# A change to a kernel

A Trainium2 kernel in Tile for eight cores. Each change is traced through the code before it is run; then its result is given, and at the end why.

## The inputs

From the reference program:

~~~python
kernel_name = 'mk_adj_resnorm_d1_adj_r2_ecdd06'
_drawn_inputs = setup_float32
def setup_float32(seed: int=0):
    np.random.seed(seed)
    _w = jnp.asarray
    def _rec_inputs():
        import jax
        import jax.numpy as jnp
        _gk = jax.random.key(0)
        x = 7.22e-05 + 1 * jax.random.normal(jax.random.fold_in(_gk, 1), (4096, 512), jnp.float32)
        _w = (1.0 + jnp.arange(4096, dtype=jnp.float32)) ** (-0.5)
        _w = _w / _w.mean()
        _pij = jnp.clip(0.000488281 * _w[:, None] * _w[None, :], 0.0, 1.0)
        _a = jax.random.uniform(jax.random.fold_in(_gk, 2), (4096, 4096)) < _pij
        _af = _a.astype(jnp.float32)
        adj = _af
        return (x, adj)
    x, adj = _rec_inputs()
    def _L0_gnn_setup():
        import jax, jax.numpy as jnp
        import numpy as np
        N = 4096
        D = 512
        key = jax.random.key(0)
        ks = jax.random.split(key, 13)
        w_scale = 1.0 / np.sqrt(D)
        inp = {'query': jax.random.normal(ks[0], (N, D), dtype=jnp.float32), 'key': jax.random.normal(ks[1], (N, D), dtype=jnp.float32), 'value': jax.random.normal(ks[2], (N, D), dtype=jnp.float32), 'adj_matrix': jax.random.randint(ks[3], (N, N), 0, 2).astype(jnp.float32), 'Wq': jax.random.normal(ks[4], (D, D), dtype=jnp.float32) * w_scale, 'bq': jax.random.normal(ks[5], (D,), dtype=jnp.float32) * 0.01, 'Wk': jax.random.normal(ks[6], (D, D), dtype=jnp.float32) * w_scale, 'bk': jax.random.normal(ks[7], (D,), dtype=jnp.float32) * 0.01, 'Wv': jax.random.normal(ks[8], (D, D), dtype=jnp.float32) * w_scale, 'bv': jax.random.normal(ks[9], (D,), dtype=jnp.float32) * 0.01, 'Wm': jax.random.normal(ks[10], (D, D), dtype=jnp.float32) * w_scale, 'bm': jax.random.normal(ks[11], (D,), dtype=jnp.float32) * 0.01}
        return inp
    _L0_gnn_all = _L0_gnn_setup()
    _L0_gnn_in = {k: v for k, v in _L0_gnn_all.items() if k in ('key', 'value', 'Wq', 'bq', 'Wk', 'bk', 'Wv', 'bv', 'Wm', 'bm')}
    del _L0_gnn_all
    return {'x': x, 'adj': adj, 'L0_gnn_key': _L0_gnn_in['key'], 'L0_gnn_value': _L0_gnn_in['value'], 'L0_gnn_Wq': _L0_gnn_in['Wq'], 'L0_gnn_bq': _L0_gnn_in['bq'], 'L0_gnn_Wk': _L0_gnn_in['Wk'], 'L0_gnn_bk': _L0_gnn_in['bk'], 'L0_gnn_Wv': _L0_gnn_in['Wv'], 'L0_gnn_bv': _L0_gnn_in['bv'], 'L0_gnn_Wm': _L0_gnn_in['Wm'], 'L0_gnn_bm': _L0_gnn_in['bm']}
def setup_float32(seed=0):
    import zlib
    import numpy as np
    out = dict(_drawn_inputs(seed))
    spreads = {}
    factors = {'L0_gnn_bq': 61.364, 'L0_gnn_bk': 64.0, 'L0_gnn_bv': 6.99, 'L0_gnn_bm': 6.509}
    for name, (base, spread) in spreads.items():
        noise = np.random.default_rng([zlib.crc32(name.encode()), seed]).standard_normal(out[name].shape)
        drawn = base * np.exp(spread * noise) if base else spread * noise
        out[name] = jnp.asarray(drawn.astype(out[name].dtype))
    for name, factor in factors.items():
        out[name] = (out[name] * factor).astype(out[name].dtype)
    return out
def setup_inputs():
    return {k: jnp.asarray(v).astype(jnp.bfloat16) for k, v in setup_float32(0).items()}
~~~

## The kernel

This version passes the check below.

~~~python
import concourse.bass as bass
import concourse.tile as tile
from concourse import mybir
from concourse.masks import make_identity
BF = mybir.dt.bfloat16
F32 = mybir.dt.float32
ACT = mybir.ActivationFunctionType
ALU = mybir.AluOpType
ENG = mybir.EngineType
N_CORES = 8
PEN = 1.0e9
NEG_SCALE = -1.0 / 64.0
def input_shard_spec():
    r = ("core_a", "core_b", "hbm")
    return {
        "x": (r, None),
        "adj": (r, None),
        "L0_gnn_Wk": (None, r),
        "L0_gnn_Wm": (r, None),
        "L0_gnn_bm": (r,),
    }
def kernel(tc: tile.TileContext, ins: dict, outs: list) -> None:
    nc = tc.nc
    out = outs[0]
    groups = [list(range(N_CORES))]
    x, adj = ins["x"], ins["adj"]
    key, value = ins["L0_gnn_key"], ins["L0_gnn_value"]
    def after(a, b):
        tc.add_manual_dep(
            a.ins, b.ins.name,
            mybir.DependencyInfo(mybir.DependencyClass.Sync, mybir.DependencyReason.DATA),
            reason="issue order")
    with tc.sbuf_pool(name="cst", bufs=1) as cst, tc.sbuf_pool(
        name="big", bufs=1
    ) as big, tc.sbuf_pool(name="wk2", bufs=2) as wk2, tc.sbuf_pool(
        name="wkt", bufs=8
    ) as wkt, tc.psum_pool(
        name="psS", bufs=2
    ) as psS, tc.psum_pool(name="psT", bufs=2) as psT, tc.psum_pool(
        name="psO", bufs=2
    ) as psO, tc.manual_schedule(engines={ENG.PE, ENG.SP, ENG.Activation}):
        def bcast(dst, src, stream, repeat="R p f -> S p R f"):
            with tc.collective(replica_groups=groups, shared_outs=[dst], sems=1, stream=stream) as cc:
                inc = cc.remote_dma_broadcast_einops(dst, src, remote_sem=cc.sems[0], repeat=repeat)
                cc.wait_inc(cc.sems[0], inc, acquire=[dst])
        def pTb():
            return psT.tile([128, 8, 128], BF, name="pTb")
        def pO():
            return psO.tile([128, 512], F32, name="pO")
        wq = cst.tile([128, 4, 512], BF, name="wq", tag="wq")
        wk = cst.tile([128, 4, 65], BF, name="wk")
        wv = cst.tile([128, 4, 512], BF, name="wv")
        wm = cst.tile([64, 512], BF, name="wm")
        x_sb = cst.tile([128, 4, 512], BF, name="x_sb")
        key_sb = cst.tile([128, 4, 512], BF, name="key_sb", tag="key")
        val_sb = cst.tile([128, 4, 512], BF, name="val_sb")
        bq = cst.tile([128, 4], BF, name="bq")
        bv = cst.tile([128, 4], BF, name="bv")
        bm = cst.tile([1, 64], BF, name="bm")
        adj_sb = [big.tile([128, 4096], BF, name=f"adj{i}") for i in range(4)]
        nc.scalar.dma_start(out=wq[:], in_=ins["L0_gnn_Wq"].rearrange("(p k) d -> p k d", k=4))
        nc.sync.dma_start(out=wk[:, :, 0:64], in_=ins["L0_gnn_Wk"].rearrange("(p k) d -> p k d", k=4))
        nc.scalar.dma_start(out=wk[:, :, 64:65], in_=ins["L0_gnn_bk"].rearrange("(p k o) -> p k o", k=4, o=1))
        pid = nc.sync.partition_id()
        nc.sync.dma_start(out=key_sb[:], in_=key.rearrange("(c r p) d -> r p c d", r=8, p=128)[bass.ds(pid, 1)].rearrange("o p c d -> (o p) c d"))
        nc.sync.dma_start(out=x_sb[:], in_=x.rearrange("(b p) d -> p b d", p=128))
        nc.scalar.dma_start(out=bq[:], in_=ins["L0_gnn_bq"].rearrange("(p k) -> p k", k=4))
        ident = cst.tile([128, 128], BF, name="ident")
        make_identity(nc, ident[:])
        warm = wk2.tile([128, 1024], BF, name="warm", tag="ab")
        nc.vector.memset(warm[:], 0.0)
        wsm = cst.tile([128, 1], F32, name="wsm")
        nc.scalar.activation(wsm[:], warm[:, 0:1], ACT.Exp)
        one1 = cst.tile([1, 128], BF, name="one1")
        nc.vector.memset(one1[:], 1.0)
        mhalf = cst.tile([128, 1], F32, name="mhalf")
        nc.vector.memset(mhalf[:], -0.5)
        A_mine = cst.tile([128, 5, 64], BF, name="A_mine")
        nc.vector.memset(A_mine[:, 4, :], 0.0)
        W2_mine = cst.tile([128, 5, 64], BF, name="W2_mine")
        nc.vector.memset(W2_mine[:, 4, :], 0.0)
        A_all = cst.tile([128, 5, 8, 64], BF, name="A_all")
        W2_all = cst.tile([128, 8, 5, 64], BF, name="W2_all")
        pw_ = psS.tile([128, 1024], F32, name="pwarm", tag="pS")
        def keep_warm(n):
            for _ in range(n):
                nc.tensor.matmul(pw_[:, 0:512], lhsT=warm[:, 0:128], rhs=warm[:, 0:512], start=True, stop=True)
        keep_warm(8)
        u = cst.tile([128, 4], BF, name="u")
        pa = pO()
        pav = pa[:, 0:260].rearrange("p (a f) -> p a f", a=4)
        for a in range(4):
            for k in range(4):
                nc.tensor.matmul(pav[:, a, :], lhsT=wq[:, k, a * 128:(a + 1) * 128], rhs=wk[:, k, :], start=k == 0, stop=k == 3)
        for k in range(4):
            nc.tensor.matmul(pa[0:1, 260:324], lhsT=bq[:, k:k + 1], rhs=wk[:, k, 0:64], start=k == 0, stop=k == 3)
        eA = nc.vector.tensor_copy(A_mine[:, 0:4, :], pav[:, :, 0:64])
        nc.vector.tensor_copy(A_mine[0:1, 4, :], pa[0:1, 260:324])
        nc.vector.tensor_copy(u[:].rearrange("p (a o) -> p a o", o=1), pav[:, :, 64:65])
        bcast(A_all[:], A_mine[:], "A", "R p a f -> S p a R f")
        kT_all = [big.tile([128, 8, 4, 128], BF, name=f"kT{c}") for c in range(4)]
        v_all = [big.tile([128, 8, 512], BF, name=f"v{c}") for c in range(4)]
        kTm = [cst.tile([128, 4, 128], BF, name=f"kTm{c}") for c in range(4)]
        def key_bcast(c):
            bcast(kT_all[c][:].rearrange("p r a b -> p r (a b)"), kTm[c][:].rearrange("p a b -> p (a b)"), f"k{c}")
        def key_T(cc):
            p = pTb()
            for j, c in enumerate(cc):
                for d in range(4):
                    nc.tensor.transpose(p[:, j * 4 + d, :], key_sb[:, c, d * 128:(d + 1) * 128], ident[:])
            r = []
            for j, c in enumerate(cc):
                if c < 2:
                    r.append(nc.vector.tensor_copy(kTm[c][:], p[:, j * 4:(j + 1) * 4, :]))
                else:
                    r.append(nc.scalar.activation(kTm[c][:], p[:, j * 4:(j + 1) * 4, :], ACT.Copy))
            return r
        def adj_load(c, gate, nts=(0, 1)):
            for nt in nts:
                d = nc.sync.dma_start(out=adj_sb[nt][:, c * 1024:(c + 1) * 1024], in_=adj[nt * 128:(nt + 1) * 128, c * 1024:(c + 1) * 1024])
                if gate is not None:
                    after(d, gate)
        keep_warm(4)
        eK0 = key_T([0])[0]
        keep_warm(5)
        key_bcast(0)
        adj_load(0, eK0)
        xT = [wk2.tile([128, 2, 512], BF, name="xT", tag="PT") for _ in range(2)]
        for hh in range(2):
            p = pTb()
            for d in range(2):
                for b in range(4):
                    nc.tensor.transpose(p[:, d * 4 + b, :], x_sb[:, b, (2 * hh + d) * 128:(2 * hh + d + 1) * 128], ident[:])
            if hh == 0:
                nc.vector.tensor_copy(xT[hh][:].rearrange("p a b -> p (a b)"), p[:].rearrange("p a b -> p (a b)"))
            else:
                nc.scalar.activation(xT[hh][:].rearrange("p a b -> p (a b)"), p[:].rearrange("p a b -> p (a b)"), ACT.Copy)
        keep_warm(2)
        eK1 = key_T([1])[0]
        key_bcast(1)
        adj_load(1, eK1)
        nc.sync.dma_start(out=wm[:], in_=ins["L0_gnn_Wm"][:, :])
        nc.sync.dma_start(out=bv[:], in_=ins["L0_gnn_bv"].rearrange("(p k) -> p k", k=4))
        nc.sync.dma_start(out=bm[:], in_=ins["L0_gnn_bm"][None, :])
        nc.sync.dma_start(out=wv[:], in_=ins["L0_gnn_Wv"].rearrange("(p k) d -> p k d", k=4))
        dval = nc.sync.dma_start(out=val_sb[:], in_=value.rearrange("(c r p) d -> r p c d", r=8, p=128)[bass.ds(pid, 1)].rearrange("o p c d -> (o p) c d"))
        c_sb = cst.tile([128, 4], F32, name="c_sb")
        g0 = cst.tile([128, 4], F32, name="g0")
        pc = pO()
        for nt in range(4):
            for a in range(4):
                nc.tensor.matmul(pc[:, nt:nt + 1], lhsT=xT[a // 2][:, a % 2, nt * 128:(nt + 1) * 128], rhs=u[:, a:a + 1], start=a == 0, stop=False)
            for k in range(4):
                nc.tensor.matmul(pc[:, nt:nt + 1], lhsT=bq[:, k:k + 1].to_broadcast([128, 128]), rhs=wk[:, k, 64:65], start=False, stop=k == 3)
        nc.vector.tensor_scalar(c_sb[:], pc[:, 0:4], NEG_SCALE, None, op0=ALU.mult)
        keep_warm(2)
        pg = pO()
        for g in range(4):
            nc.tensor.matmul(pg[:, g:g + 1], lhsT=A_all[0:1, 4, 2 * g:2 * g + 2, :].rearrange("p r f -> p (r f)"), rhs=one1[0:1, 0:1], start=True, stop=True)
        nc.vector.tensor_scalar(g0[:], pg[:, 0:4], NEG_SCALE, None, op0=ALU.mult)
        GT = [cst.tile([128, 4, 256], BF, name=f"GT{h}") for h in range(2)]
        def G_step(h):
            for g in range(4):
                p = pO() if g < 2 else psT.tile([128, 512], F32, name="pG", tag="pTb")
                for a in range(4):
                    nc.tensor.matmul(p[:, 0:256], lhsT=A_all[:, a, 2 * g:2 * g + 2, :].rearrange("p r f -> p (r f)"),
                                     rhs=xT[a // 2][:, a % 2, h * 256:(h + 1) * 256], start=a == 0, stop=a == 3)
                nc.scalar.activation(GT[h][:, g, :], p[:, 0:256], ACT.Identity, bias=g0[:, g:g + 1], scale=NEG_SCALE)
        wmT = cst.tile([128, 4, 64], BF, name="wmT")
        valT = cst.tile([128, 4, 4, 128], BF, name="valT", tag="wq")
        v_mine = cst.tile([128, 4, 512], BF, name="v_mine", tag="key")
        def wm_T():
            p = pTb()
            for k in range(4):
                nc.tensor.transpose(p[:, k, 0:64], wm[:, k::4], ident[0:64, 0:64])
            nc.scalar.activation(wmT[:], p[:, 0:4, 0:64], ACT.Copy)
        def w2_prep():
            pw = pO()
            pwv = pw[:, 0:256].rearrange("p (a f) -> p a f", a=4)
            for d in range(4):
                for k in range(4):
                    nc.tensor.matmul(pwv[:, d, :], lhsT=wv[:, k, d * 128:(d + 1) * 128], rhs=wmT[:, k, :], start=k == 0, stop=k == 3)
            for k in range(4):
                nc.tensor.matmul(pw[0:1, 256:320], lhsT=bv[:, k:k + 1], rhs=wmT[:, k, :], start=k == 0, stop=False)
            nc.tensor.matmul(pw[0:1, 256:320], lhsT=one1[0:1, 0:1], rhs=bm[:], start=False, stop=True)
            nc.scalar.activation(W2_mine[0:1, 4, :], pw[0:1, 256:320], ACT.Copy)
            e = nc.scalar.activation(W2_mine[:, 0:4, :], pwv, ACT.Copy)
            bcast(W2_all[:].rearrange("p r a b -> p r (a b)"), W2_mine[:].rearrange("p a b -> p (a b)"), "W2")
            return e
        def val_T(cc):
            p = pTb()
            for j, c in enumerate(cc):
                for d in range(4):
                    nc.tensor.transpose(p[:, j * 4 + d, :], val_sb[:, c, d * 128:(d + 1) * 128], ident[:])
            nc.scalar.activation(valT[:, cc[0]:cc[0] + len(cc)], p[:, 0:4 * len(cc), :].rearrange("p (c d) m -> p c d m", d=4), ACT.Copy)
        def v_prep(c):
            p = pO()
            for d in range(4):
                nc.tensor.matmul(p[:].rearrange("p (r f) -> p r f", r=8), lhsT=valT[:, c, d, :], rhs=W2_all[:, :, d, :], start=d == 0, stop=False)
            nc.tensor.matmul(p[:].rearrange("p (r f) -> p r f", r=8), lhsT=one1[:], rhs=W2_all[0:1, :, 4, :], start=False, stop=True)
            e = nc.scalar.activation(v_mine[:, c, :], p[:], ACT.Copy)
            bcast(v_all[c][:], v_mine[:, c, :], f"v{c}")
            return e
        out_r = out.rearrange("(r b p) d -> b p r d", r=8, p=128)
        P_t, nm_t, s_t, t_t, PT_t, O_t = {}, {}, {}, {}, {}, {}
        def S_step(nt, kc):
            p = psS.tile([128, 1024], F32, name="pS")
            for j in range(2):
                for d in range(4):
                    nc.tensor.matmul(
                        p[:, j * 512:(j + 1) * 512].rearrange("p (r m) -> p r m", r=4),
                        lhsT=GT[nt // 2][:, d, (nt % 2) * 128:(nt % 2 + 1) * 128],
                        rhs=kT_all[kc][:, 4 * j:4 * j + 4, d, :], start=d == 0, stop=d == 3)
            t = wkt.tile([128, 1024], F32, name="t")
            t_t[nt, kc] = t
            nc.vector.scalar_tensor_tensor(
                out=t[:], in0=p[:], scalar=c_sb[:, nt:nt + 1], in1=adj_sb[nt][:, kc * 1024:(kc + 1) * 1024], op0=ALU.add, op1=ALU.mult)
        def A_step(nt, kc):
            t = t_t[nt, kc]
            ab = wk2.tile([128, 1024], F32, name="ab")
            nc.scalar.activation(ab[:], t[:], ACT.Abs)
            nc.vector.tensor_scalar(ab[:], ab[:], 1e-5, PEN, op0=ALU.is_lt, op1=ALU.mult)
            nm = cst.tile([128, 1], F32, name=f"nm{kc}_{nt}")
            nc.vector.tensor_tensor_reduce(
                out=t[:], in0=t[:], in1=ab[:], scale=1.0, scalar=3.0e38 if kc == 0 else nm_t[nt][:],
                op0=ALU.add, op1=ALU.min, accum_out=nm[:])
            nm_t[nt] = nm
            if kc == 0:
                s_t[nt] = cst.tile([128, 4], F32, name=f"s{nt}")
        def E_step(nt, q):
            P = wkt.tile([128, 1024], BF, name="P")
            P_t[nt, q] = P
            nc.scalar.activation(P[:], t_t[nt, q][:], ACT.Exp, bias=nm_t[nt][:], scale=-1.0, accum_out=s_t[nt][:, q:q + 1])
        def T_step(nt, kc):
            p = pTb()
            for b in range(8):
                nc.tensor.transpose(p[:, b, :], P_t[nt, kc][:, b * 128:(b + 1) * 128], ident[:])
            PT = wk2.tile([128, 8, 128], BF, name="PT")
            PT_t[nt, kc] = PT
            nc.scalar.activation(PT[:].rearrange("p a b -> p (a b)"), p[:].rearrange("p a b -> p (a b)"), ACT.Copy)
        def MM_step(nt, kc):
            tail = nt == 3
            if kc == 0:
                if tail:
                    p = psS.tile([128, 1024], F32, name="pO3", tag="pS")
                    O_t[nt] = [(slice(0, 256), p[:, 0:256]), (slice(256, 512), p[:, 512:768])]
                else:
                    p = pO()
                    O_t[nt] = [(slice(0, 512), p[:])]
            order = [(b, h) for b in range(8) for h in O_t[nt]]
            if kc == 3:
                order = [(b, h) for h in O_t[nt] for b in range(8)]
            for b, (cs, ps) in order:
                nc.tensor.matmul(ps, lhsT=PT_t[nt, kc][:, b, :], rhs=v_all[kc][:, b, cs], start=(kc == 0 and b == 0), stop=(kc == 3 and b == 7))
            if kc == 3:
                s = wk2.tile([128, 1], F32, name="s")
                nc.vector.tensor_reduce(s[:], s_t[nt][:], axis=mybir.AxisListType.X, op=ALU.add)
                ri = wk2.tile([128, 1], F32, name="ri")
                nc.vector.reciprocal(ri[:], s[:])
                y = wk2.tile([128, 512], F32, name="y")
                st = cst.tile([128, len(O_t[nt]), 6], F32, name=f"st{nt}")
                for i, (cs, ps) in enumerate(O_t[nt]):
                    nc.vector.scalar_tensor_tensor(out=y[:, cs], in0=ps, scalar=ri[:], in1=x_sb[:, nt, cs], op0=ALU.mult, op1=ALU.add)
                    nc.vector.bn_stats(st[:, i, :], y[:, cs])
                mv = wk2.tile([128, 2], F32, name="mv")
                nc.vector.bn_aggr(mv[:], st[:])
                ve = wk2.tile([128, 1], F32, name="ve")
                nc.vector.tensor_scalar(ve[:], mv[:, 1:2], 1e-5, None, op0=ALU.add)
                rs = wk2.tile([128, 1], F32, name="rs")
                nc.gpsimd.tensor_tensor(rs[:], ve[:], mhalf[:], op=ALU.pow)
                o = wk2.tile([128, 512], BF, name="o")
                nc.vector.tensor_scalar(o[:], y[:], mv[:, 0:1], rs[:], op0=ALU.subtract, op1=ALU.mult)
                ob = big.tile([128, 8, 512], BF, name="ob", tag=f"adj{nt}")
                bcast(ob[:], o[:], f"o{nt}")
                nc.sync.dma_start(out=out_r[nt], in_=ob[:])
        G_step(0)
        S_step(0, 0)
        A_step(0, 0)
        S_step(1, 0)
        eK2 = key_T([2])[0]
        key_bcast(2)
        adj_load(2, eK2)
        A_step(1, 0)
        S_step(0, 1)
        wm_T()
        A_step(0, 1)
        S_step(1, 1)
        eW2 = w2_prep()
        eK3 = key_T([3])[0]
        key_bcast(3)
        adj_load(3, eK3)
        val_T([0, 1])
        A_step(1, 1)
        val_T([2, 3])
        S_step(0, 2)
        A_step(0, 2)
        S_step(1, 2)
        G_step(1)
        A_step(1, 2)
        v_prep(0)
        S_step(0, 3)
        A_step(0, 3)
        eV1 = v_prep(1)
        adj_load(0, eV1, (2,))
        adj_load(1, eV1, (2,))
        eV2 = v_prep(2)
        adj_load(2, eV2, (2,))
        adj_load(3, eV2, (2,))
        eV3 = v_prep(3)
        S_step(1, 3)
        for c in range(4):
            adj_load(c, eV3, (3,))
        seq = [(nt, c) for nt in range(4) for c in range(4)]
        E_step(0, 0)
        A_step(1, 3)
        E_step(0, 1)
        for j in range(17):
            if j < 16:
                nt, c = seq[j]
                if nt < 2:
                    S_step(nt + 2, c)
                T_step(nt, c)
                if nt < 2:
                    A_step(nt + 2, c)
                if j + 2 < 16:
                    E_step(*seq[j + 2])
            if j > 0:
                MM_step(*seq[j - 1])
~~~

## The check

Each version is built for the chip and then run in the instruction-level simulator with its race detector on. The run must end, and the outputs must be finite and agree with the reference within bounds. A version can fail by a data race, a semaphore race, a deadlock, NaN or inf, wrong values, a read of memory that it has not written, or a refusal by the build. The simulator fills memory that was never written with NaN and refuses most reads of bytes that still belong to an earlier tile. Tile gives a tile its slot at its first write; tiles of one tag take their slots in the order in which the code first writes them, while other ready work may be reordered; a deadlock over slots is found when the kernel is built.

## Change 1, to the kernel above

~~~diff
--- before.py
+++ after.py
@@ -1,6 +1,7 @@
 import concourse.bass as bass
 import concourse.tile as tile
 from concourse import mybir
+from concourse.libnrt import ArmIdentity, get_dma_mask_from_physical
 from concourse.masks import make_identity
 BF = mybir.dt.bfloat16
 F32 = mybir.dt.float32
@@ -10,6 +11,10 @@
 N_CORES = 8
 PEN = 1.0e9
 NEG_SCALE = -1.0 / 64.0
+def chip_ranks(arm):
+    base = int(arm) - int(arm) % N_CORES
+    cores = [ArmIdentity(base + p, n=128) for p in range(N_CORES)]
+    return {c.logical % N_CORES: c.pa for c in cores}
 def input_shard_spec():
     r = ("core_a", "core_b", "hbm")
     return {
@@ -43,6 +48,17 @@
             with tc.collective(replica_groups=groups, shared_outs=[dst], sems=1, stream=stream) as cc:
                 inc = cc.remote_dma_broadcast_einops(dst, src, remote_sem=cc.sems[0], repeat=repeat)
                 cc.wait_inc(cc.sems[0], inc, acquire=[dst])
+        def gather_rank0(dst, src, stream):
+            with tc.collective(replica_groups=groups, shared_outs=[dst[:]], sems=1, stream=stream) as cc:
+                for arm in tc.SwitchCoreId([ENG.Pool], n=128):
+                    cores = chip_ranks(arm)
+                    mine = arm.logical % N_CORES
+                    masks = {r: get_dma_mask_from_physical(pa.phys, cores[0].phys) for r, pa in cores.items()}
+                    cc.remote_dma(
+                        dst[:, mine, :], src[:], remote_sem=cc.sems[0],
+                        pid=cores[0].pnc, routing_id=cores[0].rid, dma_engine_mask=masks[mine])
+                    if mine == 0:
+                        cc.wait_inc(cc.sems[0], sum(bin(m).count("1") for m in masks.values()), acquire=[dst[:]])
         def pTb():
             return psT.tile([128, 8, 128], BF, name="pTb")
         def pO():
@@ -242,8 +258,8 @@
             tail = nt == 3
             if kc == 0:
                 if tail:
-                    p = psS.tile([128, 1024], F32, name="pO3", tag="pS")
-                    O_t[nt] = [(slice(0, 256), p[:, 0:256]), (slice(256, 512), p[:, 512:768])]
+                    ps2 = [psS.tile([128, 1024], F32, name="pO3", tag="pS") for _ in range(2)]
+                    O_t[nt] = [(slice(256 * i, 256 * i + 256), ps2[i][:, 0:256]) for i in range(2)]
                 else:
                     p = pO()
                     O_t[nt] = [(slice(0, 512), p[:])]
@@ -271,7 +287,7 @@
                 o = wk2.tile([128, 512], BF, name="o")
                 nc.vector.tensor_scalar(o[:], y[:], mv[:, 0:1], rs[:], op0=ALU.subtract, op1=ALU.mult)
                 ob = big.tile([128, 8, 512], BF, name="ob", tag=f"adj{nt}")
-                bcast(ob[:], o[:], f"o{nt}")
+                gather_rank0(ob, o, f"o{nt}")
                 nc.sync.dma_start(out=out_r[nt], in_=ob[:])
         G_step(0)
         S_step(0, 0)
~~~

### Trace

1. The hunks, in order.
 - Hunk 1: imports `ArmIdentity` and `get_dma_mask_from_physical`.
 - Hunk 2: adds `chip_ranks`, a build-time table from rank to physical address.
 - Hunk 3: adds `gather_rank0`, with a collective, one semaphore, a Pool switch over 128 arms, one `remote_dma` per arm, and a wait only in arms where `mine == 0`.
 - Hunk 4: `MM_step` at nt = 3, kc = 0 takes two psS tiles of tag "pS" and uses columns 0:256 of each.
 - Hunk 5: `bcast(ob[:], o[:], ...)` becomes `gather_rank0(ob, o, ...)`. The tile `ob` (tag `adj{nt}`, [128, 8, 512] BF) and the store that follows are unchanged.

2. Hunk 2, by hand. For arm 0, base = 0, and `cores` holds identities 0..7. For arm 13, base = 13 - 5 = 8, identities 8..15. For arm 127, base = 120, identities 120..127. The key is `c.logical % N_CORES`. If the logical ids of one chip fill eight consecutive values, the keys are 0..7 and `cores[0]` exists in every arm. `ArmIdentity` is not printed, so that property stays unproven, though `masks[mine]` uses the same key and is at least self-consistent.

3. Hunk 4, space. A psS slot is 1024 × 4 = 4096 bytes per partition, two banks. psS holds two slots (4 banks), psT two slots of 8 × 128 × 2 = 2048 bytes (2 banks), and psO two slots of 2048 bytes (2 banks). The total is 8 banks of 2 KiB, as before. The two `pO3` tiles take existing slots, so no PSUM is added.

4. Hunk 4, slots. Question: can the second `pO3` tile wait for ever? In the final loop, S_step runs at j = 0..7, the last being S_step(3, 3) at j = 7. MM_step(3, 0) runs at j = 13. The readers of the last two S tiles are the `scalar_tensor_tensor` instructions that produce `t`. T_step(3, 0) needs P, which needs E_step(3, 0), which needs `nm` from A_step(3, 3), which needs every `t` of nt = 3. Both slots therefore drain before anything needs them, and no later "pS" tile exists. Closed: no cycle.

5. Hunk 4, accumulation groups. Columns 0:256 of tile 0 lie in that tile's first bank, and 0:256 of tile 1 in its own first bank. For kc = 0 the order is (b0,h0), (b0,h1), (b1,h0)..., with `start` true at b = 0 for each half. The Trainium skill's PSUM page says that a first matmul clears the written bits of the whole 2 KiB bank on the quadrants it writes, so two open groups on the same quadrants that each have a `start` must not share a bank. They are in different slots here, so neither clears the other's bits. At kc = 3 half 0 ends after eight matmuls, and VectorE reads it while half 1 is still accumulating in another bank. `y[:, cs]` uses slices 0:256 and 256:512, and `st` has two entries of 6. The values are unchanged.

6. Hunk 3, the data sent. In the arm for rank 0 the transfer is `dst[:, 0, :]` from `src[:]`, both [128, 512]. For rank 3 it is `dst[:, 3, :]`, for rank 7 `dst[:, 7, :]`. Every arm addresses `pid=cores[0].pnc, routing_id=cores[0].rid`, so all eight slices land in rank 0's `ob`. They are disjoint, and together they cover 8 × 512 columns. On rank 0 the tile is full.

7. Hunk 3, the count. Rank 0 waits for `sum(bin(m).count("1") for m in masks.values())`, the number of engines summed over all eight masks. Each sender uses `masks[mine]`, computed from its own physical address towards `cores[0].phys`, and rank 0's own send is included. The Trainium skill's DMA page says each participating engine's last descriptor is a strongly ordered +1 to the semaphore. If an increment is posted per engine in the mask, the sum is exact and only the full count satisfies the wait. Whether `remote_dma` adds more is not shown. Each of the four calls has its own stream, `o0`..`o3`, and its own `cc.sems[0]`, so no obvious sharing exists.

8. Hunk 3, the other ranks. Question: who writes `ob` on rank 1? The old `bcast` with repeat "R p f -> S p R f" delivered a copy to every core, and every core ran `cc.wait_inc(cc.sems[0], inc, acquire=[dst])`. In the new code no arm addresses rank 1: all eight senders name `cores[0]`. No local instruction writes `ob` either, since its only uses are `gather_rank0(ob, o, ...)` and the store. On ranks 1..7 the tile receives zero bytes.

9. Is `ob` still read there? The line `nc.sync.dma_start(out=out_r[nt], in_=ob[:])` is outside the switch and carries no rank test. All eight cores issue it, for nt = 0, 1, 2 and 3. Each reads 8 × 512 × 2 = 8192 bytes per partition of `ob`.

10. What lies in those bytes? The tag is `adj{nt}` with bufs = 1, and `adj_sb[nt]` is [128, 4096] BF, also 8192 bytes. The slot is exactly the one that held adjacency rows. On rank 1 at nt = 0 the bytes were last written by the four `adj_load` DMAs and last read by S_step(0, 3). The acquire that hands them to `ob` is under `if mine == 0:`, so rank 1 never executes it. The store reads bytes that still belong to the earlier tile, or, if the slot was handed over at entry by `shared_outs`, bytes that nothing wrote since.

11. Can something close this? `shared_outs=[dst[:]]` runs on all ranks and may mark the tile as a collective output for dependency tracking. That is bookkeeping and moves no data into rank 1. If only rank 0's output were compared, values on the other ranks would not matter, but a refused read stops the run regardless of comparison. Were the bytes accepted, rank 1's output would be 0/1 adjacency values, wrong rather than refused.

12. Source reuse: `o` is wk2 with two slots, so nt = 2 rewrites the slot of nt = 0. On ranks 1..7 no printed wait follows the send. Whether the collective tracks the local read of `src` is left out of the printed lines, so this stays a possible lesser fault.

13. Weighing. The PSUM split closes at steps 3 to 5, and rank 0's gather looks complete at steps 6 and 7. The unconditional store on ranks 1..7 is met on every schedule, first at nt = 0, and reads an `ob` that no rank fills there. The forecast is a refusal of that read as another tile's bytes or unwritten memory. The main remaining doubt is whether the collective's `shared_outs` satisfies the simulator and only rank 0's output is compared.

Verdict before the run: it reads memory that it has not written, or goes out of bounds (chance of passing: 29 in 100).

### Result

The version read memory that it had not written, or went out of bounds.

~~~text
concourse.bass_interp.WorkerFailure: Worker process crashed during simulation: 2 (exit code 1), 3 (exit code 1), 4 (exit code 1), 5 (exit code 1), 6 (exit code 1), 7 (exit code 1), 8 (exit code 1)
Worker 2 raised RuntimeError: Attempt to read data for sbuf tensor ob_837 (id: 114) accessed memory that's potentially conflicting with
- adj0_127 (line 76, id: 16)
(The other workers' errors are in this exception's `raised`, and on stderr.)
~~~

## Trying a fix

Steps 9 and 10 found it: worker 2 refuses to read `ob_837` (id 114), whose bytes still belong to `adj0_127` (id 16). Workers 2 to 8 fit ranks 1 to 7. The store needs rank 0's condition, as the gather deliberately fills only rank 0.

~~~diff
--- before.py
+++ after.py
@@ -289,5 +289,7 @@
                 ob = big.tile([128, 8, 512], BF, name="ob", tag=f"adj{nt}")
                 gather_rank0(ob, o, f"o{nt}")
-                nc.sync.dma_start(out=out_r[nt], in_=ob[:])
+                for arm in tc.SwitchCoreId([ENG.Pool], n=128):
+                    if arm.logical % N_CORES == 0:
+                        nc.gpsimd.dma_start(out=out_r[nt], in_=ob[:])
         G_step(0)
         S_step(0, 0)
~~~

Only rank 0 now reads `ob`, after the gather's announced count; ranks 1 to 7 send their slice and issue no store. The store moves to Pool because the switch runs there, and peers wait for nothing that this store produces. Two risks remain: the engine count in `gather_rank0` may differ from what the sends add, and `out` on ranks 1 to 7 stays unwritten, which fails if those copies are compared. A pass is somewhat likelier than not. Chance of passing: 62 in 100.

The patched version passed the check.

The run confirms that a store kept to rank 0 removes the refused read, that the check accepts ranks 1 to 7 leaving `out` unwritten, and that the engine count agrees with the sends in the simulator; nothing was run on a chip. The patch cures the fault and keeps both parts of the change. It gives up the SP queue for the store: Pool, which also computes `rs` and sends the slices, now issues it. Hunk 4 was never run alone.

## Why change 1 failed

The deciding rule, that bytes still belonging to an earlier tile may not be read, comes from the check as printed and from the message. Before the change `bcast` pushed every slice to every core and announced the count on each, which protected the store.

`cc.wait_inc` executes nothing itself; it makes this core's later accesses to `dst` wait. At the join the other arms are padded up to rank 0's count, which brings them no data.

On a chip (not run) seven cores would store adjacency bytes as their outputs. Harm depends on whether those outputs are used, which is not printed; the patched version leaves them unstored and passes.

The trace in hindsight. The forecast was right and the cause is the real one; steps 8 to 10 decided it. One sentence of step 10 is false: it treats the acquire as something rank 0 executes and rank 1 skips. `cc.wait_inc` only declares a count, on rank 0 too, and what rank 1 lacks is the data. The slot count of eight banks, the 8192 bytes and the trip j = 13 recount correctly.

Step 2 on logical ids and step 7 on one increment per mask bit rested on unprinted code; the patched version keeps both lines, so the check accepts them. Of step 10's alternative, bytes unwritten since a handover, the message shows only a conflict with an adjacency tile. Step 12's doubt about `o` concerns lines that the patched version leaves as they were, and the detector accepts them. Step 13's doubt has two halves: `shared_outs` did not satisfy the simulator, while the missing outputs of ranks 1 to 7 did not fail the patched version.

To carry over. When a broadcast is narrowed to a gather on one core, list every later read of the destination and check that, on each core that issues it, it reads only bytes which that core has received or written itself, and that a read of received bytes is ordered after the count announced there.
